# Re-banking and reordering of the pipeline prologue and of the last three images in the raw-Bass non-local attention kernel

A Trainium2 kernel in raw Bass, reviewed for correctness before it was run.

## The reference

~~~python
import numpy as np
import jax
import jax.numpy as jnp
def _softmax(x, axis=-1):
    return jax.nn.softmax(x, axis=axis)
def _gelu(x):
    return jax.nn.gelu(x, approximate=True)
def _silu(x):
    return jax.nn.silu(x)
def _sigmoid(x):
    return jax.nn.sigmoid(x)
def _layernorm(x, axis=-1, eps=1e-05):
    m = jnp.mean(x, axis=axis, keepdims=True)
    v = jnp.var(x, axis=axis, keepdims=True)
    return (x - m) / jnp.sqrt(v + eps)
def _scatter_add(tgt, idx, src, axis=0):
    return tgt.at[idx].add(src)
def _segment_sum(src, seg, n):
    return jax.ops.segment_sum(src, seg, n)
kernel_name = 'mk_conv_seq_d1_conv_nhwc512_r2_ec8667'
def setup_inputs(seed: int=0):
    np.random.seed(seed)
    _w = jnp.asarray
    def _rec_inputs():
        import jax
        import jax.numpy as jnp
        _gk = jax.random.key(seed)
        x = -0.000125 + 0.9999 * jax.random.normal(jax.random.fold_in(_gk, 1), (16, 32, 32, 256), jnp.float32)
        return x
    x = _rec_inputs()
    def _L0_conv_setup():
        import jax, jax.numpy as jnp
        import numpy as np
        C = 256
        def _maxpool2x2(x):
            B, H, W, Cc = x.shape
            return x.reshape(B, H // 2, 2, W // 2, 2, Cc).max(axis=(2, 4))
        key = jax.random.key(seed)
        ks = jax.random.split(key, 6)
        x = jax.random.normal(ks[0], (16, 32, 32, C), dtype=jnp.float32)
        s = lambda k, i, o: jax.random.normal(k, (i, o), dtype=jnp.float32) / np.sqrt(i)
        W_theta = s(ks[1], C, C // 8)
        W_phi = s(ks[2], C, C // 8)
        W_g = s(ks[3], C, C // 2)
        W_o = s(ks[4], C // 2, C)
        gamma = jnp.float32(0.7)
        return {'x': x, 'W_theta': W_theta, 'W_phi': W_phi, 'W_g': W_g, 'W_o': W_o, 'gamma': gamma}
    _L0_conv_all = _L0_conv_setup()
    _L0_conv_in = {k: v for k, v in _L0_conv_all.items() if k in ('W_theta', 'W_phi', 'W_g', 'W_o', 'gamma')}
    del _L0_conv_all
    return {'x': x, 'L0_conv_W_theta': _L0_conv_in['W_theta'], 'L0_conv_W_phi': _L0_conv_in['W_phi'], 'L0_conv_W_g': _L0_conv_in['W_g'], 'L0_conv_W_o': _L0_conv_in['W_o'], 'L0_conv_gamma': _L0_conv_in['gamma']}
def reference(x, L0_conv_W_theta, L0_conv_W_phi, L0_conv_W_g, L0_conv_W_o, L0_conv_gamma):
    import jax
    import jax.numpy as jnp
    def _L0_conv_ref(x, W_theta, W_phi, W_g, W_o, gamma):
        import jax, jax.numpy as jnp
        import numpy as np
        C = 256
        def _maxpool2x2(x):
            B, H, W, Cc = x.shape
            return x.reshape(B, H // 2, 2, W // 2, 2, Cc).max(axis=(2, 4))
        B, H, W, Cc = x.shape
        S = H * W
        Sk = S // 4
        theta = jnp.einsum('bhwc,cd->bhwd', x, W_theta)
        phi = _maxpool2x2(jnp.einsum('bhwc,cd->bhwd', x, W_phi))
        g = _maxpool2x2(jnp.einsum('bhwc,cd->bhwd', x, W_g))
        theta = theta.reshape(B, S, Cc // 8)
        phi = phi.reshape(B, Sk, Cc // 8)
        g = g.reshape(B, Sk, Cc // 2)
        beta = jax.nn.softmax(jnp.einsum('bqd,bkd->bqk', theta, phi), axis=-1)
        tmp = jnp.einsum('bqk,bkv->bqv', beta, g).reshape(B, H, W, Cc // 2)
        o = jnp.einsum('bhwv,vc->bhwc', tmp, W_o)
        return gamma * o + x
    def _gn(v, G=32, eps=1e-05):
        B_, H_, W_, C_ = v.shape
        g = v.reshape(B_, H_, W_, G, C_ // G)
        m = jnp.mean(g, axis=(1, 2, 4), keepdims=True)
        s = jnp.var(g, axis=(1, 2, 4), keepdims=True)
        return ((g - m) / jnp.sqrt(s + eps)).reshape(v.shape)
    def _ln_c(v, eps=1e-06):
        m = jnp.mean(v, axis=-1, keepdims=True)
        s = jnp.var(v, axis=-1, keepdims=True)
        return (v - m) / jnp.sqrt(s + eps)
    def _ln_t(v, eps=1e-05):
        m = jnp.mean(v, axis=-1, keepdims=True)
        s = jnp.var(v, axis=-1, keepdims=True)
        return (v - m) / jnp.sqrt(s + eps)
    def _to_tokens(v):
        B_, H_, W_, C_ = v.shape
        return v.reshape(B_, H_ * W_, C_)
    def _from_tokens(t, like):
        return t.reshape(like.shape)
    x = _L0_conv_ref(x, L0_conv_W_theta, L0_conv_W_phi, L0_conv_W_g, L0_conv_W_o, L0_conv_gamma)
    return x
_drawn_inputs = setup_inputs
def setup_inputs(seed=0):
    import zlib
    import numpy as np
    out = dict(_drawn_inputs(seed))
    spreads = {}
    factors = {}
    for name, (base, spread) in spreads.items():
        noise = np.random.default_rng([zlib.crc32(name.encode()), seed]).standard_normal(out[name].shape)
        drawn = base * np.exp(spread * noise) if base else spread * noise
        out[name] = jnp.asarray(drawn.astype(out[name].dtype))
    for name, factor in factors.items():
        out[name] = (out[name] * factor).astype(out[name].dtype)
    return out
~~~

## The kernel before

This version passed the check below.

~~~python
import concourse.bass as bass
from concourse import mybir
from contextlib import ExitStack
B, H, W, C = 16, 32, 32, 256
P = 128
DK = C // 8
DV = C // 2
Q = H * W
NK = Q // 4
WIN = 4
TILES = Q // P
CC = C // P
KC = NK // P
HALF = Q // 2
HT = TILES // 2
THETA = 3 * DK
STACK = THETA + 2
GW = C + 2
PROJ = P + DV
WARM = 8
def nonlocal_block(nc, xt, xn, w_proj, w_out, out):
    f32, f32r = mybir.dt.float32, mybir.dt.float32r
    ALU = mybir.AluOpType
    ACT = mybir.ActivationFunctionType
    AX = mybir.AxisListType
    ctx = ExitStack()
    with ctx:
        def sb(name, shape, dt=f32):
            return ctx.enter_context(nc.sbuf_tensor(name, shape, dt))
        def bank(name):
            return ctx.enter_context(nc.psum_tensor(name, [P, HALF], f32))
        def sem(name):
            return ctx.enter_context(nc.semaphore(name))
        ident = sb("ident", [P, P])
        w_sb = sb("w_sb", [P, CC, PROJ])
        w_hi, w_lo = sb("w_hi", [P, CC, PROJ], f32r), sb("w_lo", [P, CC, PROJ], f32r)
        wo_sb, w_og = sb("wo_sb", [P, C + 1]), sb("w_og", [P, C])
        wo_hi, wo_lo = sb("wo_hi", [P, C], f32r), sb("wo_lo", [P, C], f32r)
        x_t = sb("x_t", [P, 2, 2, CC, HALF])
        x_hi, x_lo = sb("x_hi", [P, 2, 2, CC, HALF], f32r), sb("x_lo", [P, 2, 2, CC, HALF], f32r)
        x_n = sb("x_n", [P, 2, 2, HT, C])
        y_sb = sb("y_sb", [P, 2, HT, C])
        theta = sb("theta", [P, 3, Q], f32r)
        phi = sb("phi", [P, 3, NK], f32r)
        g_max = sb("g_max", [P, NK])
        g_hi, g_lo = sb("g_hi", [P, NK], f32r), sb("g_lo", [P, NK], f32r)
        G_hi, G_lo = sb("G_hi", [P, 3, KC, GW], f32r), sb("G_lo", [P, 3, KC, GW], f32r)
        neg_parts = sb("neg_parts", [P, P])
        neg_hi, neg_lo = sb("neg_hi", [TILES, P], f32r), sb("neg_lo", [TILES, P], f32r)
        e_sb = sb("e_sb", [P, 4, HALF])
        e_hi, e_lo = sb("e_hi", [P, 2, 4, HALF], f32r), sb("e_lo", [P, 2, 4, HALF], f32r)
        r_sum = sb("r_sum", [P, TILES])
        proj = [bank("proj0"), bank("proj1")]
        score = [bank("score0"), bank("score1")]
        shift = [bank("shift0"), bank("shift1")]
        outb = [bank("out0"), bank("out1")]
        neg_bank = score[1]
        phi_max = outb[1][THETA:P, 0:NK]
        LAST = B - 1
        def value_bank(i, h):
            return shift[h] if i == 0 else proj[h]
        def mix_bank(i):
            return outb[0] if i < 2 else proj[0] if i == LAST else score[0]
        def out_bank(i, t):
            if i >= LAST - 1:
                return (outb[0], outb[1], shift[0], shift[1])[t % 4]
            return shift[t - 2] if t in (2, 3) else outb[t % 2]
        def shift_bank(i, n):
            if i == LAST:
                return (score[0], score[1], proj[1], score[0])[n]
            return shift[n % 2]
        w_in, wo_in, warm_ready = sem("w_in"), sem("wo_in"), sem("warm_ready")
        x0_in = sem("x0_in")
        xt_in = [[sem(f"xt_in{s}{h}") for h in range(2)] for s in range(2)]
        xn_in = [[sem(f"xn_in{s}{h}") for h in range(2)] for s in range(2)]
        neg_in = [sem(f"neg_in{s}") for s in range(3)]
        y_out = [sem(f"y_out{h}") for h in range(2)]
        fixed_ready, ident_zero, ident_ready = sem("fixed_ready"), sem("ident_zero"), sem("ident_ready")
        w_hi_ready, w_lo_ready = sem("w_hi_ready"), sem("w_lo_ready")
        wog_ready, wo_hi_ready, wo_lo_ready = sem("wog_ready"), sem("wo_hi_ready"), sem("wo_lo_ready")
        x0_hi_ready = [sem(f"x0_hi_ready{c}") for c in range(CC)]
        x0_lo_ready = sem("x0_lo_ready")
        x_hi_ready, x_lo_ready = sem("x_hi_ready"), sem("x_lo_ready")
        tp_ready, g_ready = sem("tp_ready"), sem("g_ready")
        theta_hi_ready, theta_lo_ready = sem("theta_hi_ready"), sem("theta_lo_ready")
        phi_pooled, phi_hi_ready, phi_lo_ready = sem("phi_pooled"), sem("phi_hi_ready"), sem("phi_lo_ready")
        g_pooled, g_hi_ready, g_lo_ready = sem("g_pooled"), sem("g_hi_ready"), sem("g_lo_ready")
        G_ready, G_hi_ready, G_lo_ready = sem("G_ready"), sem("G_hi_ready"), sem("G_lo_ready")
        score_ready, max_ready = sem("score_ready"), sem("max_ready")
        neg_hi_ready, neg_lo_ready = sem("neg_hi_ready"), sem("neg_lo_ready")
        neg_turned = sem("neg_turned")
        shifted_ready, e_ready, e_lo_ready = sem("shifted_ready"), sem("e_ready"), sem("e_lo_ready")
        out_ready, r_ready, y_ready = sem("out_ready"), sem("r_ready"), sem("y_ready")
        block = ctx.enter_context(nc.Block())
        def loads(i):
            return 16 * (i // 2 + 1)
        def loads_t(i, h):
            return loads(i) - 16 if i % 2 == 0 and h == 0 else loads(i)
        def neg_loads(i):
            return 32 * (i // 3 + 1)
        def max_row(i, r):
            return theta[THETA + r:THETA + r + 1, i % 3, :].bitcast(f32).rearrange("r (t n) -> r t n", t=TILES)
        def real(i):
            return 0 <= i < B
        @block.sync
        def _(sp):
            def load_t(i, h):
                if i >= 2:
                    sp.wait_ge(x_lo_ready, 2 * (i - 2) + h + 1)
                sp.dma_start(x_t[:, i % 2, h], xt[i, h]).then_inc(xt_in[i % 2][h], 16)
            def load_n(i, h):
                if i >= 2:
                    sp.wait_ge(y_ready, TILES * (i - 2) + HT * h + HT)
                sp.dma_start(x_n[:, i % 2, h], xn[i, h]).then_inc(xn_in[i % 2][h], 16)
            def max_into_stack(i):
                sp.wait_ge(neg_lo_ready, i + 1)
                sp.dma_start(max_row(i, 1), neg_lo[:, :].bitcast(f32)).then_inc(neg_in[i % 3], 16)
            def store(i, h):
                sp.wait_ge(y_ready, TILES * i + HT * h + HT)
                sp.dma_start(out[i, h], y_sb[:, h]).then_inc(y_out[h], 16)
            sp.dma_start(w_sb[:, :, :], w_proj).then_inc(w_in, 16)
            sp.dma_start(x_t[:, 0, 0], xt[0, 0]).then_inc(x0_in, 16)
            load_t(0, 1)
            sp.dma_start(wo_sb[:, :], w_out).then_inc(wo_in, 16)
            for i in (1, 2):
                for h in range(2):
                    load_t(i, h)
            for h in range(2):
                load_n(0, h)
            for h in range(2):
                load_t(3, h)
            max_into_stack(0)
            for s in range(2, LAST):
                a, b, d = s, s - 1, s - 2
                max_into_stack(b)
                for h in range(2):
                    if a + 2 < B:
                        load_t(a + 2, h)
                store(d, 0)
                for h in range(2):
                    load_n(b, h)
                store(d, 1)
            max_into_stack(LAST - 1)
            for h in range(2):
                load_n(LAST - 1, h)
            store(LAST - 2, 0)
            load_n(LAST, 0)
            max_into_stack(LAST)
            store(LAST - 2, 1)
            load_n(LAST, 1)
            store(LAST - 1, 0)
            store(LAST - 1, 1)
            store(LAST, 0)
            sp.wait_ge(y_ready, TILES * LAST + 6)
            sp.dma_start(out[LAST, 1, :, 0:2, :], y_sb[:, 1, 0:2, :]).then_inc(y_out[1], 16)
            sp.wait_ge(y_ready, TILES * LAST + 8)
            sp.dma_start(out[LAST, 1, :, 3:4, :], y_sb[:, 1, 3:4, :]).then_inc(y_out[1], 16)
            sp.wait_ge(y_out[0], 16 * B)
            sp.wait_ge(y_out[1], 16 * (B + 2))
        @block.tensor
        def _(pe):
            def first_project():
                for n, c in ((0, 0), (1, 0), (0, 1), (1, 1), (2, 1), (2, 0)):
                    if n == 0:
                        pe.wait_ge(x0_hi_ready[c], 1)
                        pe.wait_ge(w_hi_ready, 1)
                    elif n == 1:
                        pe.wait_ge(w_lo_ready, 1)
                    else:
                        pe.wait_ge(x0_lo_ready, 2 - c)
                    w, x = ((w_hi, x_hi), (w_lo, x_hi), (w_hi, x_lo))[n]
                    last = nc.tensor.matmul(proj[0][:, :], w[:, c, 0:P], x[:, 0, 0, c, :],
                                            start=(n == 0 and c == 0), stop=(n == 2 and c == 0))
                last.then_inc(tp_ready, 1)
            def project(i, h, cols, bank_, done):
                for c in range(CC):
                    for n, (w, x) in enumerate(((w_hi, x_hi), (w_lo, x_hi), (w_hi, x_lo))):
                        last = nc.tensor.matmul(bank_[:, :], w[:, c, cols:cols + P], x[:, i % 2, h, c, :],
                                                start=(c == 0 and n == 0), stop=(c == CC - 1 and n == 2))
                last.then_inc(done, 1)
            def theta_phi(i, h):
                if i == 1:
                    pe.wait_ge(theta_lo_ready, h + 1)
                    pe.wait_ge(phi_pooled, h + 1)
                elif i > 1:
                    pe.wait_ge(g_pooled, 2 * (i - 1) + h + 1)
                if i == 0:
                    pe.wait_ge(x0_lo_ready, CC + 1)
                else:
                    pe.wait_ge(x_lo_ready, 2 * i + h + 1)
                project(i, h, 0, proj[h], tp_ready)
            def values(i, h):
                if i > 0:
                    pe.wait_ge(theta_lo_ready, 2 * i + h + 1)
                    pe.wait_ge(phi_pooled, 2 * i + h + 1)
                project(i, h, P, value_bank(i, h), g_ready)
            def scores(i, n):
                if n == 0:
                    pe.wait_ge(theta_lo_ready, 2 * i + 2)
                    pe.wait_ge(phi_lo_ready, i + 1)
                    if i == 1 or i == LAST:
                        pe.wait_ge(max_ready, 4 * (i - 1) + 3)
                    elif i > 1:
                        pe.wait_ge(G_lo_ready, i + 1)
                elif n == 1:
                    if i > 0:
                        pe.wait_ge(neg_lo_ready, i)
                else:
                    pe.wait_ge(max_ready, 4 * i + n - 1)
                for k in range(2):
                    t = 2 * n + k
                    last = nc.tensor.matmul(score[n % 2][:, NK * k:NK * (k + 1)],
                                            theta[0:THETA, i % 3, P * t:P * (t + 1)], phi[0:THETA, i % 3, :],
                                            start=(k == 0), stop=True, skip_group_check=True)
                last.then_inc(score_ready, 1)
            def turn_max(i):
                if i == 0:
                    pe.wait_ge(ident_ready, 1)
                    pe.wait_ge(fixed_ready, 4)
                pe.wait_ge(max_ready, 4 * i + 4)
                nc.tensor.transpose(neg_bank[:, 0:P], neg_parts[:, :], ident[:, :]).then_inc(neg_turned, 1)
            def mix(i):
                if i == 0:
                    pe.wait_ge(wo_lo_ready, 1)
                elif i == 1:
                    pe.wait_ge(G_lo_ready, 1)
                elif i == LAST:
                    pe.wait_ge(g_pooled, 2 * i + 1)
                else:
                    pe.wait_ge(max_ready, 4 * (i - 1) + 3)
                pe.wait_ge(g_hi_ready, i + 1)
                pe.wait_ge(g_lo_ready, i + 1)
                n = 0
                for k in range(KC):
                    cells = slice(P * k, P * (k + 1))
                    for g, w in ((g_hi, wo_hi), (g_hi, wo_lo), (g_lo, wo_hi)):
                        last = nc.tensor.matmul(mix_bank(i)[:, C * k:C * (k + 1)], g[:, cells], w[:, :],
                                                start=(n == 0), stop=(n % 3 == 2), skip_group_check=True)
                        n += 1
                last.then_inc(G_ready, 1)
            def shifted(i, n):
                h, k = divmod(n, KC)
                if n == 0:
                    pe.wait_ge(neg_in[i % 3], neg_loads(i))
                if i == LAST:
                    if n == 0:
                        pe.wait_ge(max_ready, 4 * i + 3)
                    elif n == 1:
                        pe.wait_ge(neg_lo_ready, i + 1)
                    elif n == 2:
                        pe.wait_ge(g_pooled, 2 * i + 2)
                    else:
                        pe.wait_ge(e_ready, 4 * i + 1)
                elif n >= 2:
                    pe.wait_ge(e_ready, 4 * i + n - 1)
                elif i > 0:
                    pe.wait_ge(y_ready, TILES * (i - 1) + 2 + n + 1)
                else:
                    pe.wait_ge(g_pooled, n + 1)
                nc.tensor.matmul(shift_bank(i, n)[:, :], phi[0:STACK, i % 3, P * k:P * (k + 1)],
                                 theta[0:STACK, i % 3, HALF * h:HALF * (h + 1)],
                                 start=True, stop=True).then_inc(shifted_ready, 1)
            def output(i, t):
                h, w = divmod(t, HT)
                if t == 0:
                    pe.wait_ge(G_lo_ready, max(i + 1, 2))
                if t == 1 and real(i + 2):
                    pe.wait_ge(phi_lo_ready, i + 3)
                if i == LAST:
                    pe.wait_ge(y_ready, TILES * i + t - 4 + 1)
                elif t < 2:
                    if i > 0:
                        pe.wait_ge(y_ready, TILES * (i - 1) + 6 + t + 1)
                elif t < 4:
                    pe.wait_ge(e_ready, 4 * i + t + 1)
                elif i == LAST - 1:
                    pe.wait_ge(y_ready, TILES * i + t - 4 + 1)
                else:
                    pe.wait_ge(y_ready, TILES * i + (t - 4 if t < 6 else t - 2) + 1)
                cells = slice(P * w, P * (w + 1))
                n = 0
                for k in range(KC):
                    if w == 0:
                        pe.wait_ge(e_ready, 4 * i + KC * h + k + 1)
                    for e, G in ((e_hi, G_hi), (e_hi, G_lo), (e_lo, G_hi)):
                        if w == 0 and e is e_lo:
                            pe.wait_ge(e_lo_ready, 4 * i + KC * h + k + 1)
                        last = nc.tensor.matmul(out_bank(i, t)[:, 0:GW], e[:, i % 2, KC * h + k, cells], G[:, i % 3, k, :],
                                                start=(n == 0), stop=(n == 3 * KC - 1))
                        n += 1
                last.then_inc(out_ready, 1)
            def outputs(i, ts):
                for t in ts:
                    output(i, t)
            pe.wait_ge(warm_ready, 1)
            for n in range(WARM):
                nc.tensor.matmul(score[0][:, :], e_lo[:, 1, 3, 0:P], e_lo[:, 1, 3, :], start=True, stop=True)
            first_project()
            values(0, 0)
            theta_phi(0, 1)
            values(0, 1)
            scores(0, 0)
            scores(0, 1)
            theta_phi(1, 0)
            scores(0, 2)
            scores(0, 3)
            theta_phi(1, 1)
            values(1, 0)
            turn_max(0)
            mix(0)
            values(1, 1)
            theta_phi(2, 0)
            shifted(0, 0)
            scores(1, 0)
            shifted(0, 1)
            theta_phi(2, 1)
            mix(1)
            scores(1, 1)
            shifted(0, 2)
            values(2, 0)
            scores(1, 2)
            shifted(0, 3)
            values(2, 1)
            scores(1, 3)
            for s in range(2, B):
                a, b, d = s, s - 1, s - 2
                if s > 2:
                    for h in range(2):
                        theta_phi(a, h)
                        scores(b, h)
                        shifted(d, 2 + h)
                    for h in range(2):
                        values(a, h)
                        scores(b, 2 + h)
                if a < LAST:
                    outputs(d, (0, 1, 2))
                    turn_max(b)
                    outputs(d, (3, 4))
                    mix(a)
                    output(d, 5)
                    shifted(b, 0)
                    shifted(b, 1)
                    outputs(d, (6, 7))
            outputs(LAST - 2, (0, 1))
            turn_max(LAST - 1)
            scores(LAST, 0)
            outputs(LAST - 2, (2, 3))
            scores(LAST, 1)
            output(LAST - 2, 4)
            shifted(LAST - 1, 0)
            shifted(LAST - 1, 1)
            output(LAST - 2, 5)
            scores(LAST, 2)
            shifted(LAST - 1, 2)
            scores(LAST, 3)
            outputs(LAST - 2, (6, 7))
            shifted(LAST - 1, 3)
            turn_max(LAST)
            outputs(LAST - 1, (0, 1, 2, 3))
            shifted(LAST, 0)
            shifted(LAST, 1)
            shifted(LAST, 2)
            mix(LAST)
            output(LAST - 1, 4)
            shifted(LAST, 3)
            outputs(LAST - 1, (5, 6, 7))
            outputs(LAST, range(TILES))
        @block.scalar
        def _(act):
            def x_high(i, h):
                act.wait_ge(xt_in[i % 2][h], loads_t(i, h))
                if i >= 2:
                    act.wait_ge(g_ready, 2 * (i - 2) + h + 1)
                nc.scalar.copy(x_hi[:, i % 2, h], x_t[:, i % 2, h]).then_inc(x_hi_ready, 1)
            def first_x_high(c):
                act.wait_ge(x0_in, 16)
                nc.scalar.copy(x_hi[:, 0, 0, c, :], x_t[:, 0, 0, c, :]).then_inc(x0_hi_ready[c], 1)
            def theta_high(i, h):
                act.wait_ge(tp_ready, 2 * i + h + 1)
                nc.scalar.copy(theta[0:THETA, i % 3, HALF * h:HALF * (h + 1)],
                               proj[h][0:THETA, :]).then_inc(theta_hi_ready, 1)
            def phi_high(i):
                act.wait_ge(phi_pooled, 2 * i + 2)
                nc.scalar.copy(phi[0:DK, i % 3, :], phi_max)
                nc.scalar.copy(phi[DK:2 * DK, i % 3, :], phi_max).then_inc(phi_hi_ready, 1)
            def g_high(i):
                act.wait_ge(g_pooled, 2 * i + 2)
                if i > 0:
                    act.wait_ge(G_ready, i)
                nc.scalar.copy(g_hi[:, :], g_max[:, :]).then_inc(g_hi_ready, 1)
            def neg_high(i):
                act.wait_ge(neg_turned, i + 1)
                if i > 0:
                    act.wait_ge(neg_in[(i - 1) % 3], neg_loads(i - 1))
                nc.scalar.copy(neg_hi[:, :], neg_bank[0:TILES, 0:P]).then_inc(neg_hi_ready, 1)
                act.wait_ge(neg_hi_ready, i + 1)
                act.dma_start(max_row(i, 0), neg_hi[:, :].bitcast(f32)).then_inc(neg_in[i % 3], 16)
            def G_high(i):
                act.wait_ge(G_ready, i + 1)
                nc.scalar.copy(G_hi[:, i % 3, :, 0:C],
                               mix_bank(i)[:, :].rearrange("p (k c) -> p k c", k=KC)).then_inc(G_hi_ready, 1)
            def exps(i, n):
                h = n // KC
                act.wait_ge(shifted_ready, 4 * i + n + 1)
                if i >= 2:
                    act.wait_ge(out_ready, TILES * (i - 2) + HT * h + HT)
                nc.scalar.activation(e_hi[:, i % 2, n, :], shift_bank(i, n)[:, :], ACT.Exp)
                if i > 0:
                    act.wait_ge(e_lo_ready, 4 * (i - 1) + n + 1)
                nc.scalar.activation(e_sb[:, n, :], shift_bank(i, n)[:, :], ACT.Exp).then_inc(e_ready, 1)
            first_x_high(0)
            x_high(0, 1)
            theta_high(0, 0)
            act.wait_ge(wog_ready, 1)
            nc.scalar.copy(wo_hi[:, :], w_og[:, :]).then_inc(wo_hi_ready, 1)
            x_high(1, 0)
            x_high(1, 1)
            theta_high(0, 1)
            phi_high(0)
            theta_high(1, 0)
            g_high(0)
            x_high(2, 0)
            theta_high(1, 1)
            x_high(2, 1)
            neg_high(0)
            phi_high(1)
            G_high(0)
            g_high(1)
            theta_high(2, 0)
            exps(0, 0)
            exps(0, 1)
            theta_high(2, 1)
            G_high(1)
            phi_high(2)
            exps(0, 2)
            exps(0, 3)
            for s in range(2, B):
                a, b, d = s, s - 1, s - 2
                if s > 2:
                    for h in range(2):
                        theta_high(a, h)
                        exps(d, 2 + h)
                    phi_high(a)
                if a < LAST:
                    x_high(a + 1, 0)
                    x_high(a + 1, 1)
                if a < LAST:
                    g_high(a)
                neg_high(b)
                if a < LAST:
                    G_high(a)
                exps(b, 0)
                exps(b, 1)
            exps(LAST - 1, 2)
            neg_high(LAST)
            exps(LAST - 1, 3)
            g_high(LAST)
            exps(LAST, 0)
            exps(LAST, 1)
            G_high(LAST)
            exps(LAST, 2)
            exps(LAST, 3)
            act.wait_ge(y_ready, TILES * LAST + 7)
            act.dma_start(out[LAST, 1, :, 2:3, :], y_sb[:, 1, 2:3, :]).then_inc(y_out[1], 16)
        @block.gpsimd
        def _(pool):
            nc.gpsimd.memset(e_lo[:, 1, 3, :].bitcast(f32), 0.0).then_inc(warm_ready, 1)
            nc.gpsimd.memset(ident[:, :], 0.0).then_inc(ident_zero, 1)
            pool.wait_ge(ident_zero, 1)
            nc.gpsimd.affine_select(out=ident[:, :], in_=ident[:, :], compare_op=ALU.not_equal, fill=1.0,
                                    base=0, pattern=[[-1, P]], channel_multiplier=1).then_inc(ident_ready, 1)
            def x_low(i, h):
                pool.wait_ge(x_hi_ready, 2 * i + h)
                nc.gpsimd.tensor_tensor(x_lo[:, i % 2, h], x_t[:, i % 2, h], x_hi[:, i % 2, h].bitcast(f32),
                                        ALU.subtract).then_inc(x_lo_ready, 1)
            def e_low(i, n):
                pool.wait_ge(e_ready, 4 * i + n + 1)
                nc.gpsimd.tensor_tensor(e_lo[:, i % 2, n, :], e_sb[:, n, :], e_hi[:, i % 2, n, :].bitcast(f32),
                                        ALU.subtract).then_inc(e_lo_ready, 1)
            def g_low(i):
                pool.wait_ge(g_hi_ready, i + 1)
                nc.gpsimd.tensor_tensor(g_lo[:, :], g_max[:, :], g_hi[:, :].bitcast(f32),
                                        ALU.subtract).then_inc(g_lo_ready, 1)
            pool.wait_ge(wo_in, 16)
            nc.gpsimd.tensor_scalar(w_og[:, :], wo_sb[:, 0:C], wo_sb[:, C:C + 1], None, ALU.mult).then_inc(wog_ready, 1)
            pool.wait_ge(wo_hi_ready, 1)
            nc.gpsimd.tensor_tensor(wo_lo[:, :], w_og[:, :], wo_hi[:, :].bitcast(f32),
                                    ALU.subtract).then_inc(wo_lo_ready, 1)
            pool.wait_ge(x0_lo_ready, CC + 1)
            nc.gpsimd.sem_inc(x_lo_ready, 2)
            x_low(1, 0)
            x_low(1, 1)
            g_low(0)
            x_low(2, 0)
            x_low(2, 1)
            g_low(1)
            e_low(0, 0)
            e_low(0, 1)
            for s in range(2, B):
                a, b, d = s, s - 1, s - 2
                e_low(d, 2)
                e_low(d, 3)
                if a < LAST:
                    x_low(a + 1, 0)
                    g_low(a)
                    x_low(a + 1, 1)
                e_low(b, 0)
                e_low(b, 1)
            e_low(LAST - 1, 2)
            e_low(LAST - 1, 3)
            g_low(LAST)
            for n in range(4):
                e_low(LAST, n)
        @block.vector
        def _(dve):
            v = nc.vector
            def phi_pool(i, h):
                dve.wait_ge(tp_ready, 2 * i + h + 1)
                if h == 0 and i >= 3:
                    dve.wait_ge(y_ready, TILES * (i - 3) + TILES)
                v.tensor_reduce(phi_max[:, P * h:P * (h + 1)], proj[h][THETA:P, :].rearrange("p (w n) -> p n w", w=WIN),
                                AX.X, ALU.max).then_inc(phi_pooled, 1)
            def theta_low(i, h):
                rows, pixels = slice(DK, 2 * DK), slice(HALF * h, HALF * (h + 1))
                dve.wait_ge(theta_hi_ready, 2 * i + h + 1)
                v.tensor_tensor(theta[rows, i % 3, pixels], proj[h][rows, :], theta[rows, i % 3, pixels].bitcast(f32),
                                ALU.subtract).then_inc(theta_lo_ready, 1)
            def phi_low(i):
                dve.wait_ge(phi_hi_ready, i + 1)
                v.tensor_tensor(phi[2 * DK:THETA, i % 3, :], phi_max, phi[0:DK, i % 3, :].bitcast(f32),
                                ALU.subtract).then_inc(phi_lo_ready, 1)
            def g_pool(i, h):
                dve.wait_ge(g_ready, 2 * i + h + 1)
                if i > 0:
                    dve.wait_ge(g_lo_ready, i)
                v.tensor_reduce(g_max[:, P * h:P * (h + 1)], value_bank(i, h)[:, :].rearrange("p (w n) -> p n w", w=WIN),
                                AX.X, ALU.max).then_inc(g_pooled, 1)
            def maxima(i, n):
                dve.wait_ge(score_ready, 4 * i + n + 1)
                if n == 0 and i > 0:
                    dve.wait_ge(neg_turned, i)
                v.tensor_reduce(neg_parts[:, 2 * n:2 * n + 2], score[n % 2][:, :].rearrange("p (t k) -> p t k", t=2),
                                AX.X, ALU.max, negate=True).then_inc(max_ready, 1)
            def neg_low(i):
                dve.wait_ge(neg_hi_ready, i + 1)
                if i > 0:
                    dve.wait_ge(neg_in[(i - 1) % 3], neg_loads(i - 1))
                v.tensor_tensor(neg_lo[:, :], neg_bank[0:TILES, 0:P], neg_hi[:, :].bitcast(f32),
                                ALU.subtract).then_inc(neg_lo_ready, 1)
            def G_low(i):
                dve.wait_ge(G_hi_ready, i + 1)
                v.tensor_tensor(G_lo[:, i % 3, :, 0:C], mix_bank(i)[:, :].rearrange("p (k c) -> p k c", k=KC),
                                G_hi[:, i % 3, :, 0:C].bitcast(f32), ALU.subtract).then_inc(G_lo_ready, 1)
            def reciprocal(i, t):
                dve.wait_ge(out_ready, TILES * i + t + 1)
                v.reciprocal(r_sum[:, t:t + 1], out_bank(i, t)[:, C:C + 1]).then_inc(r_ready, 1)
            def finish(i, t):
                h, w = divmod(t, HT)
                if w == 0:
                    dve.wait_ge(xn_in[i % 2][h], loads(i))
                    if i > 0:
                        dve.wait_ge(y_out[h], 16 * i)
                dve.wait_ge(r_ready, TILES * i + t + 1)
                v.scalar_tensor_tensor(y_sb[:, h, w, :], out_bank(i, t)[:, 0:C], r_sum[:, t:t + 1],
                                       x_n[:, i % 2, h, w, :], ALU.mult, ALU.add).then_inc(y_ready, 1)
            v.memset(neg_parts[:, :], 0.0).then_inc(fixed_ready, 1)
            v.memset(phi[THETA:STACK, :, :].bitcast(f32), 1.0).then_inc(fixed_ready, 1)
            v.memset(G_hi[:, :, :, C:GW].bitcast(f32), 1.0).then_inc(fixed_ready, 1)
            v.memset(G_lo[:, :, :, C:GW].bitcast(f32), 0.0).then_inc(fixed_ready, 1)
            dve.wait_ge(w_in, 16)
            v.tensor_copy(w_hi[:, :, :], w_sb[:, :, :]).then_inc(w_hi_ready, 1)
            dve.wait_ge(w_hi_ready, 1)
            v.tensor_tensor(w_lo[:, :, :], w_sb[:, :, :], w_hi[:, :, :].bitcast(f32),
                            ALU.subtract).then_inc(w_lo_ready, 1)
            dve.wait_ge(x0_in, 16)
            v.tensor_copy(x_hi[:, 0, 0, 1, :], x_t[:, 0, 0, 1, :]).then_inc(x0_hi_ready[1], 1)
            for c in (1, 0):
                dve.wait_ge(x0_hi_ready[c], 1)
                v.tensor_tensor(x_lo[:, 0, 0, c, :], x_t[:, 0, 0, c, :], x_hi[:, 0, 0, c, :].bitcast(f32),
                                ALU.subtract).then_inc(x0_lo_ready, 1)
            def finishes(i, ts):
                for t in ts:
                    reciprocal(i, t)
                    finish(i, t)
            phi_pool(0, 0)
            dve.wait_ge(x_hi_ready, 1)
            v.tensor_tensor(x_lo[:, 0, 1], x_t[:, 0, 1], x_hi[:, 0, 1].bitcast(f32),
                            ALU.subtract).then_inc(x0_lo_ready, 1)
            theta_low(0, 0)
            g_pool(0, 0)
            phi_pool(0, 1)
            theta_low(0, 1)
            phi_low(0)
            g_pool(0, 1)
            maxima(0, 0)
            maxima(0, 1)
            phi_pool(1, 0)
            theta_low(1, 0)
            maxima(0, 2)
            maxima(0, 3)
            phi_pool(1, 1)
            theta_low(1, 1)
            neg_low(0)
            phi_low(1)
            g_pool(1, 0)
            G_low(0)
            g_pool(1, 1)
            phi_pool(2, 0)
            theta_low(2, 0)
            maxima(1, 0)
            phi_pool(2, 1)
            theta_low(2, 1)
            G_low(1)
            phi_low(2)
            maxima(1, 1)
            g_pool(2, 0)
            maxima(1, 2)
            g_pool(2, 1)
            maxima(1, 3)
            for s in range(2, B):
                a, b, d = s, s - 1, s - 2
                if s > 2:
                    for h in range(2):
                        phi_pool(a, h)
                        theta_low(a, h)
                        maxima(b, h)
                    phi_low(a)
                    g_pool(a, 0)
                    maxima(b, 2)
                    if a < LAST:
                        g_pool(a, 1)
                    maxima(b, 3)
                if a < LAST:
                    finishes(d, (0, 1))
                    neg_low(b)
                    finishes(d, (2, 3, 4, 5))
                    G_low(a)
                    finishes(d, (6, 7))
            finishes(LAST - 2, (0,))
            neg_low(LAST - 1)
            maxima(LAST, 0)
            finishes(LAST - 2, (1,))
            maxima(LAST, 1)
            finishes(LAST - 2, (2, 3, 4, 5))
            maxima(LAST, 2)
            maxima(LAST, 3)
            finishes(LAST - 2, (6,))
            neg_low(LAST)
            finishes(LAST - 2, (7,))
            g_pool(LAST, 1)
            finishes(LAST - 1, (0, 1, 2, 3, 4))
            G_low(LAST)
            finishes(LAST - 1, (5, 6, 7))
            finishes(LAST, range(TILES))
_INS = ["x", "L0_conv_W_theta", "L0_conv_W_phi", "L0_conv_W_g", "L0_conv_W_o", "L0_conv_gamma"]
def kernel(**inputs):
    import numpy as _np
    import concourse.bacc as _bacc
    from concourse import mybir as _mybir
    from concourse.bass_utils import run_bass_kernel_spmd as _run
    nc = _bacc.Bacc("TRN2", target_bir_lowering=False, num_devices=1)
    x, w_t, w_p, w_g, w_o, gamma = (_np.asarray(inputs[name]) for name in _INS)
    cells = x.reshape(B, 2, 8, 2, 16, 2, C)
    laid = {
        "in_xt": cells.transpose(0, 1, 6, 3, 5, 4, 2).reshape(B, 2, CC, P, HALF).transpose(0, 1, 3, 2, 4),
        "in_xn": cells.transpose(0, 1, 4, 2, 3, 5, 6).reshape(B, 2, P, HT, C),
        "in_w_proj": _np.concatenate([w_t, w_t, w_t, w_p, w_g], axis=1).reshape(CC, P, PROJ).transpose(1, 0, 2),
        "in_w_out": _np.concatenate([w_o, _np.broadcast_to(_np.reshape(gamma, (1, 1)), (P, 1))], axis=1),
    }
    arrays, args = {}, []
    for name, a in laid.items():
        arrays[name] = _np.ascontiguousarray(a)
        args.append(nc.dram_tensor(name, a.shape, _mybir.dt.from_np(a.dtype), kind="ExternalInput").ap())
    out = nc.dram_tensor("out", (B, 2, P, HT, C), _mybir.dt.float32, kind="ExternalOutput").ap()
    nonlocal_block(nc, *args, out)
    r = _run(nc, [arrays], core_ids=[0])
    y = r.results[0]["out"].reshape(B, 2, 16, 8, 2, 2, C).transpose(0, 1, 3, 4, 2, 5, 6)
    return y.reshape(B, H, W, C)
~~~

## The change

The change shortens the fill and drain of the software pipeline over the 16 images. Image 1's value projections move to the shift banks, so `proj` frees earlier for `theta_phi(2, h)`, and `theta_phi(1, 0)` is moved before `scores(0, 0)`. The scalar, gpsimd and vector prologues are reordered to match. At the end, image 13's outputs rotate over `outb[0]`, `outb[1]` and `proj[0]`, so image 14's shifted scores need only wait for image 13's exponentials, and the maxima and finishes are interleaved more finely.

~~~diff
--- before.py
+++ after.py
@@ -57,14 +57,16 @@
         neg_bank = score[1]
         phi_max = outb[1][THETA:P, 0:NK]
         LAST = B - 1
         def value_bank(i, h):
-            return shift[h] if i == 0 else proj[h]
+            return shift[h] if i < 2 else proj[h]
         def mix_bank(i):
             return outb[0] if i < 2 else proj[0] if i == LAST else score[0]
         def out_bank(i, t):
             if i >= LAST - 1:
                 return (outb[0], outb[1], shift[0], shift[1])[t % 4]
+            if i == LAST - 2:
+                return (outb[0], outb[1], proj[0])[t % 3]
             return shift[t - 2] if t in (2, 3) else outb[t % 2]
         def shift_bank(i, n):
             if i == LAST:
                 return (score[0], score[1], proj[1], score[0])[n]
@@ -178,20 +180,22 @@
                         last = nc.tensor.matmul(bank_[:, :], w[:, c, cols:cols + P], x[:, i % 2, h, c, :],
                                                 start=(c == 0 and n == 0), stop=(c == CC - 1 and n == 2))
                 last.then_inc(done, 1)
             def theta_phi(i, h):
-                if i == 1:
-                    pe.wait_ge(theta_lo_ready, h + 1)
-                    pe.wait_ge(phi_pooled, h + 1)
-                elif i > 1:
+                if i in (1, 2):
+                    pe.wait_ge(theta_lo_ready, 2 * (i - 1) + h + 1)
+                    pe.wait_ge(phi_pooled, 2 * (i - 1) + h + 1)
+                elif i > 2:
                     pe.wait_ge(g_pooled, 2 * (i - 1) + h + 1)
                 if i == 0:
                     pe.wait_ge(x0_lo_ready, CC + 1)
                 else:
                     pe.wait_ge(x_lo_ready, 2 * i + h + 1)
                 project(i, h, 0, proj[h], tp_ready)
             def values(i, h):
-                if i > 0:
+                if i == 1:
+                    pe.wait_ge(g_pooled, h + 1)
+                elif i > 1:
                     pe.wait_ge(theta_lo_ready, 2 * i + h + 1)
                     pe.wait_ge(phi_pooled, 2 * i + h + 1)
                 project(i, h, P, value_bank(i, h), g_ready)
             def scores(i, n):
@@ -224,9 +228,9 @@
                     pe.wait_ge(wo_lo_ready, 1)
                 elif i == 1:
                     pe.wait_ge(G_lo_ready, 1)
                 elif i == LAST:
-                    pe.wait_ge(g_pooled, 2 * i + 1)
+                    pe.wait_ge(y_ready, TILES * (i - 2) + 6)
                 else:
                     pe.wait_ge(max_ready, 4 * (i - 1) + 3)
                 pe.wait_ge(g_hi_ready, i + 1)
                 pe.wait_ge(g_lo_ready, i + 1)
@@ -252,12 +256,14 @@
                     else:
                         pe.wait_ge(e_ready, 4 * i + 1)
                 elif n >= 2:
                     pe.wait_ge(e_ready, 4 * i + n - 1)
+                elif i == LAST - 1:
+                    pe.wait_ge(e_ready, 4 * (i - 1) + n + 3)
                 elif i > 0:
                     pe.wait_ge(y_ready, TILES * (i - 1) + 2 + n + 1)
                 else:
-                    pe.wait_ge(g_pooled, n + 1)
+                    pe.wait_ge(g_pooled, 2 + n + 1)
                 nc.tensor.matmul(shift_bank(i, n)[:, :], phi[0:STACK, i % 3, P * k:P * (k + 1)],
                                  theta[0:STACK, i % 3, HALF * h:HALF * (h + 1)],
                                  start=True, stop=True).then_inc(shifted_ready, 1)
             def output(i, t):
@@ -270,8 +276,12 @@
                     pe.wait_ge(y_ready, TILES * i + t - 4 + 1)
                 elif t < 2:
                     if i > 0:
                         pe.wait_ge(y_ready, TILES * (i - 1) + 6 + t + 1)
+                elif i == LAST - 2 and t == 2:
+                    pe.wait_ge(g_pooled, 2 * LAST + 1)
+                elif i == LAST - 2:
+                    pe.wait_ge(y_ready, TILES * i + t - 3 + 1)
                 elif t < 4:
                     pe.wait_ge(e_ready, 4 * i + t + 1)
                 elif i == LAST - 1:
                     pe.wait_ge(y_ready, TILES * i + t - 4 + 1)
@@ -298,18 +308,18 @@
             first_project()
             values(0, 0)
             theta_phi(0, 1)
             values(0, 1)
+            theta_phi(1, 0)
             scores(0, 0)
             scores(0, 1)
-            theta_phi(1, 0)
+            values(1, 0)
             scores(0, 2)
             scores(0, 3)
             theta_phi(1, 1)
-            values(1, 0)
             turn_max(0)
+            values(1, 1)
             mix(0)
-            values(1, 1)
             theta_phi(2, 0)
             shifted(0, 0)
             scores(1, 0)
             shifted(0, 1)
@@ -410,19 +420,19 @@
                 nc.scalar.activation(e_sb[:, n, :], shift_bank(i, n)[:, :], ACT.Exp).then_inc(e_ready, 1)
             first_x_high(0)
             x_high(0, 1)
             theta_high(0, 0)
+            x_high(1, 0)
             act.wait_ge(wog_ready, 1)
             nc.scalar.copy(wo_hi[:, :], w_og[:, :]).then_inc(wo_hi_ready, 1)
-            x_high(1, 0)
             x_high(1, 1)
             theta_high(0, 1)
             phi_high(0)
+            x_high(2, 0)
             theta_high(1, 0)
             g_high(0)
-            x_high(2, 0)
+            x_high(2, 1)
             theta_high(1, 1)
-            x_high(2, 1)
             neg_high(0)
             phi_high(1)
             G_high(0)
             g_high(1)
@@ -482,17 +492,17 @@
                 nc.gpsimd.tensor_tensor(g_lo[:, :], g_max[:, :], g_hi[:, :].bitcast(f32),
                                         ALU.subtract).then_inc(g_lo_ready, 1)
             pool.wait_ge(wo_in, 16)
             nc.gpsimd.tensor_scalar(w_og[:, :], wo_sb[:, 0:C], wo_sb[:, C:C + 1], None, ALU.mult).then_inc(wog_ready, 1)
-            pool.wait_ge(wo_hi_ready, 1)
-            nc.gpsimd.tensor_tensor(wo_lo[:, :], w_og[:, :], wo_hi[:, :].bitcast(f32),
-                                    ALU.subtract).then_inc(wo_lo_ready, 1)
             pool.wait_ge(x0_lo_ready, CC + 1)
             nc.gpsimd.sem_inc(x_lo_ready, 2)
             x_low(1, 0)
             x_low(1, 1)
+            pool.wait_ge(wo_hi_ready, 1)
+            nc.gpsimd.tensor_tensor(wo_lo[:, :], w_og[:, :], wo_hi[:, :].bitcast(f32),
+                                    ALU.subtract).then_inc(wo_lo_ready, 1)
+            x_low(2, 0)
             g_low(0)
-            x_low(2, 0)
             x_low(2, 1)
             g_low(1)
             e_low(0, 0)
             e_low(0, 1)
@@ -581,31 +591,31 @@
             def finishes(i, ts):
                 for t in ts:
                     reciprocal(i, t)
                     finish(i, t)
-            phi_pool(0, 0)
             dve.wait_ge(x_hi_ready, 1)
             v.tensor_tensor(x_lo[:, 0, 1], x_t[:, 0, 1], x_hi[:, 0, 1].bitcast(f32),
                             ALU.subtract).then_inc(x0_lo_ready, 1)
+            phi_pool(0, 0)
             theta_low(0, 0)
+            phi_pool(0, 1)
             g_pool(0, 0)
-            phi_pool(0, 1)
             theta_low(0, 1)
             phi_low(0)
             g_pool(0, 1)
+            phi_pool(1, 0)
             maxima(0, 0)
             maxima(0, 1)
-            phi_pool(1, 0)
-            theta_low(1, 0)
             maxima(0, 2)
             maxima(0, 3)
+            theta_low(1, 0)
             phi_pool(1, 1)
+            neg_low(0)
             theta_low(1, 1)
-            neg_low(0)
+            g_pool(1, 0)
             phi_low(1)
-            g_pool(1, 0)
+            g_pool(1, 1)
             G_low(0)
-            g_pool(1, 1)
             phi_pool(2, 0)
             theta_low(2, 0)
             maxima(1, 0)
             phi_pool(2, 1)
@@ -630,20 +640,22 @@
                     if a < LAST:
                         g_pool(a, 1)
                     maxima(b, 3)
                 if a < LAST:
-                    finishes(d, (0, 1))
+                    finishes(d, (0,))
                     neg_low(b)
-                    finishes(d, (2, 3, 4, 5))
+                    finishes(d, (1, 2, 3, 4, 5))
                     G_low(a)
                     finishes(d, (6, 7))
             finishes(LAST - 2, (0,))
             neg_low(LAST - 1)
+            finishes(LAST - 2, (1,))
             maxima(LAST, 0)
-            finishes(LAST - 2, (1,))
+            finishes(LAST - 2, (2,))
             maxima(LAST, 1)
-            finishes(LAST - 2, (2, 3, 4, 5))
+            finishes(LAST - 2, (3, 4))
             maxima(LAST, 2)
+            finishes(LAST - 2, (5,))
             maxima(LAST, 3)
             finishes(LAST - 2, (6,))
             neg_low(LAST)
             finishes(LAST - 2, (7,))
~~~

## The check

The check is the build for the chip, then a run in the instruction-level simulator with its race detector on. The run must end, and the outputs must be finite and agree with the reference within bounds. The ways it can end:

A. it passes
B. a data race: two accesses to the same memory (SBUF, PSUM or DRAM) that nothing orders, a PSUM bank conflict among them
C. a semaphore race: a wait that different increments can meet, or an increment or clear that is not ordered with a wait and can change what the wait sees
D. deadlock or hang: instructions wait on each other for ever, whether the build finds the cycle, the simulator stops, or the run times out
E. NaN or inf turns up in an output or on the way
F. wrong values: finite, but they differ from the reference by more than the check allows
G. a read of memory that was never written or still holds another tile's data, or an access out of bounds
H. the build refuses the kernel: no space, an operand or instruction that the hardware rules do not allow, or a check of the builder such as low-precision accumulation
I. the chip stops the program with an error

## The review, before the run

**Shift banks, prologue.** `values(1, h)` overwrites `shift[h]` after `g_pooled >= h + 1`, which is `g_pool(0, h)`. `shifted(0, n)` then waits `g_pooled >= 2 + n + 1`, which is `g_pool(1, n)`. Both readers are covered.

**Proj banks.** `theta_phi(2, h)` waits `theta_lo_ready` and `phi_pooled` at 3 + h. Those are the last readers of `proj[h]`, since image 1's values no longer go there. Image 3 onward still uses `g_pooled`. Safe.

**Tail banks.**
- `output(13, 2)` takes `proj[0]` after `g_pooled >= 31`, which is `g_pool(15, 0)`.
- Tiles 3 to 7 wait for `finish(13, t-3)`, matching the rotation of three.
- `mix(15)` waits `y_ready >= 8*13 + 6`, which is `finish(13, 5)`, the last reader of `proj[0]`.
- `shifted(14, 0)` and `shifted(14, 1)` wait `e_ready >= 55` and `56`, the last exponentials of image 13. Image 13 no longer puts outputs in `shift`.
- `output(14, 0)` and `output(14, 1)` wait for finishes 6 and 7 of image 13, which sit in `outb[0]` and `outb[1]`. Safe.

**x buffers.** `x_high(2, h)` still waits `g_ready >= h + 1`. `x_low` keeps the order (1,0), (1,1), (2,0), (2,1), so `x_lo_ready` reaches 3, 4, 5, 6 as the PE expects. Moving `wo_lo` later is covered by `wo_lo_ready` in `mix(0)`.

**Deadlock.** The prologue order resolves:
- `phi_pool(1, 0)` needs tp 3, which needs only `theta_low(0, 0)`, `phi_pool(0, 0)` and `x_low(1, 0)`.
- `g_pool(1, 0)` needs `g_low(0)`, which needs `g_high(0)` and hence `g_pool(0, 1)`, already issued.
- In the tail, `maxima(15, 1)` follows `finish(13, 2)`, whose output precedes `scores(15, 1)`.
- `scores(15, 1)` needs `neg_low(14)`, which follows only `finish(13, 0)`.
- `turn_max(15)` needs `maxima(15, 3)` behind `finish(13, 5)`, and that output is issued earlier.

No cycle was found.

**Bank conflicts between engines.** ScalarE reads `proj[h][0:96]` while VectorE reads rows 96 to 127. These are different quadrants, as before. `phi_low` waits for `phi_high`, so ScalarE has left `phi_max` before it is rewritten.

**Least trusted: `phi_max`, which is `outb[1][96:128, 0:256]`.** It has one copy, written by `phi_pool` and read by `phi_high` and `phi_low`.

In the old order, `theta_phi(1, 0)` followed `scores(0, 0)`, which waits `phi_lo_ready >= 1`. Hence `tp_ready >= 3` proved that `phi_low(0)` had finished reading before `phi_pool(1, 0)` wrote. Now `theta_phi(1, 0)` precedes `scores(0, 0)` and waits only for `theta_lo_ready >= 1`, `phi_pooled >= 1` and `x_lo_ready >= 3`. None of these includes `phi_low(0)`. `g_pool(0, 1)` lies between the two on VectorE, but its `g_ready >= 2` does not include it either.

The same loss occurs one image later. `theta_phi(2, 0)` used to wait `g_pooled >= 3`, with `g_pool(1, 0)` behind `phi_low(1)`. Now it waits `theta_lo_ready >= 3` and `phi_pooled >= 3`, both earlier than `phi_low(1)`. `G_low(0)` does not close the gap, because `G_high(0)` depends on `phi_high(1)` and `mix(0)`, not on `phi_low(1)`. The second halves, `phi_pool(1, 1)` and `phi_pool(2, 1)`, stay ordered through `scores(0, 0)` and `scores(1, 0)`.

What remains is VectorE program order for a write after a read. The Trainium skill's VectorE page says the pipeline drain is no fence for a same-engine read after a write; it does not condemn this direction. The kernel itself guards an equivalent pair, though. `dve.wait_ge(y_ready, TILES * (i - 3) + TILES)` in `phi_pool` only orders VectorE's own `finish` reads of `outb[1]` before its write. Every other such VectorE pair in the old version was ordered by a semaphore. If the detector wants completion rather than issue order, this is a race. If issue order suffices, the version passes.

**Numerics, shapes, dtypes.** The arithmetic is unchanged. `[P, 258]` fits `proj[0]`, and each new group begins with `start=True`.

Chances: A 0.39, B 0.53, C 0.01, D 0.03, E 0.005, F 0.015, G 0.01, H 0.005, I 0.005.

Forecast: B

## The result

The version failed with a data race.

~~~text
RaceCondition: Single-core race (core 0)
WRITE(out1) without proper synchronization with prior op READ(out1) which is DVE instruction #16, but this WRITE is only synchronized with DVE instructions through #13.
Prior Instruction I-3335 : DVE TensorTensor wait:S[phi_hi_ready]>=1 out=[dt.float32r@phi_set+49152:[[768, 32], [1, 256]]] in=[dt.float32@out1_set+49152:[[512, 32], [1, 256]], dt.float32@phi_set:[[768, 32], [1, 256]]] op=AluOpType.subtract  update:S[phi_lo_ready]++1
Current Instruction I-3339 : DVE TensorReduce wait:S[tp_ready]>=3 out=[dt.float32@out1_set+49152:[[512, 32], [1, 128]]] in=[dt.float32@proj0_set+49152:[[512, 32], [1, 128], [128, 4]]] op=AluOpType.max axis=AxisListType.X  update:S[phi_pooled]++1
~~~

## The repair

A later version passed the same check. Against the failing version:

~~~diff
--- before.py
+++ after.py
@@ -528,6 +528,8 @@
                 dve.wait_ge(tp_ready, 2 * i + h + 1)
                 if h == 0 and i >= 3:
                     dve.wait_ge(y_ready, TILES * (i - 3) + TILES)
+                elif h == 0 and i > 0:
+                    dve.wait_ge(phi_lo_ready, i)
                 v.tensor_reduce(phi_max[:, P * h:P * (h + 1)], proj[h][THETA:P, :].rearrange("p (w n) -> p n w", w=WIN),
                                 AX.X, ALU.max).then_inc(phi_pooled, 1)
             def theta_low(i, h):
~~~

## Why

**Fault.** `phi_max` is `outb[1][THETA:P, 0:NK]`, a single copy that every image shares. `phi_pool(1, 0)` writes its first 128 columns while no semaphore shows that `phi_low(0)` has finished reading it.

**The tool's two instructions.** The prior one waits on `phi_hi_ready` at 1, subtracts, and increments `phi_lo_ready`: that is `phi_low(0)`. The current one waits on `tp_ready` at 3. In `phi_pool`, `2 * i + h + 1 = 3` gives i = 1, h = 0. The offset 49152 in `out1` is 96 rows of 512, which is partition `THETA`.

**The numbers.** VectorE instructions in code order:
- 1 to 4 are the memsets, 5 and 6 are `w_hi` and `w_lo`, and 7 is the `x_hi` copy.
- 8 and 9 are the two `x_lo` chunks, and 10 is `x_lo[:, 0, 1]`.
- 11 is `phi_pool(0, 0)`, 12 is `theta_low(0, 0)` and 13 is `phi_pool(0, 1)`.
- 14 is `g_pool(0, 0)`, 15 is `theta_low(0, 1)` and 16 is `phi_low(0)`.
- 17 is `g_pool(0, 1)` and 18 is `phi_pool(1, 0)`.

So #16 is `phi_low(0)`. The figure 13 follows from the waits before #18. `phi_low(0)` waits on `phi_hi_ready`, and `phi_high(0)` waited for `phi_pooled` at 2, which is #13. `tp_ready` at 3 comes from `theta_phi(1, 0)`, which waits for `theta_lo_ready` at 1 (#12) and `phi_pooled` at 1 (#11), and for x data that reaches back only to #10. Nothing reaches #16.

**What the change removed.** Before it, the PE issued `scores(0, 0)` ahead of `theta_phi(1, 0)`, and `scores(0, 0)` waits for `pe.wait_ge(phi_lo_ready, i + 1)`. `tp_ready` at 3 then implied that `phi_low(0)` was complete. Moving `theta_phi(1, 0)` ahead cut that link. Program order on VectorE remained, and the detector does not accept it for this write after a read.

**The second site, by reading.** `theta_phi(2, 0)` formerly waited for `g_pooled` at 3. In the old VectorE order that increment came from `g_pool(1, 0)`, after `phi_low(1)`. The changed wait, `theta_lo_ready` and `phi_pooled` at 3, is met by `theta_low(1, 0)` and `phi_pool(1, 0)`, which stand before `phi_low(1)`. The run stopped at the first report, so a report here was not seen.

**The repair.** It adds only `elif h == 0 and i > 0:` and `dve.wait_ge(phi_lo_ready, i)`.
- At i = 1 this waits for `phi_low(0)`, and at i = 2 for `phi_low(1)`, so it covers both sites.
- The second halves follow on the same engine after that wait.
- From i = 3 the existing `y_ready` wait serves. `finish(i - 3, 7)` follows `phi_low(i - 1)` on VectorE, so its increment implies that read is over.
- It cannot deadlock, because `phi_low(i - 1)` stands earlier in the same queue.

The wait is on the reader's own completion, so it supplies the missing order rather than hiding the report. All of the diff is concerned with the fault. The re-banked `proj` and `shift` banks and the reordered tail are untouched and passed with it.

**Not settled.** The cost of the wait is not shown. Nor is it shown whether guarding i = 1 alone would have passed.

## On a chip

Harm on a chip looks unlikely, though nothing shown ran on one. By the model of held instructions on the Trainium skill's VectorE page, `g_pool(0, 1)`, which stands between the two, starts only when every earlier Vector instruction has finished: its PSUM input starts at partition 0, while `phi_low(0)`, the last reader of PSUM, started at 96. The page calls this a model, so the semaphore is still the ordering to rely on.

## The review in hindsight

The review forecast B and named the pair that the tool reported. The deciding step was to ask what `tp_ready >= 3` used to prove: "Hence `tp_ready >= 3` proved that `phi_low(0)` had finished reading before `phi_pool(1, 0)` wrote." It then listed the waits left in `theta_phi(1, 0)` and found `phi_low(0)` in none of them.

It left open whether issue order on one engine would satisfy the detector, and gave B only 0.53. The best evidence in the code was the one it cited, the `y_ready` wait in `phi_pool`, which guards VectorE's own earlier reads of the same bank.

One gap is real. It worked out images 1 and 2 for `phi_max` but never closed image 3 onward. There `g_pooled`, still awaited in `theta_phi`, and `y_ready` both come from VectorE instructions issued after `phi_low(i - 1)`. That check would have shown that the hole was confined to the prologue, which is where the repair puts its wait.

## What to carry to other kernels

When work is moved earlier on one engine, list what each of its completion increments used to imply through the waits issued before it, and look for buffers that relied on that implication without a wait of their own. Do the same when a wait is replaced by an earlier semaphore. This race detector did not accept VectorE program order for a write after a read, so for a single-copy scratch area check that a wait implies its last reader's completion. Check the first trips separately, since a guard such as `i >= 3` leaves them to incidental ordering.
